# A change to a kernel

A Trainium2 kernel in Tile. Each change is traced through the code before it is run; then its result is given, and at the end why.

## The inputs

From the reference program:

~~~python
kernel_name = 'mk_decoder_postln_d1_seqx_r4_360cb6'
~~~

The reference program's inputs, by name, type and shape:

~~~text
x: float32 [16, 256, 512]
ctx_2048: float32 [16, 256, 512]
mask_Bx1x2048_fk1: float32 [16, 1, 512]
L0_attn_W_in_states: float32 [1024, 512]
L0_attn_W_in_gates: float32 [1024, 512]
L0_attn_conv_w: float32 [1024, 4]
L0_attn_conv_b: float32 [1024]
L0_attn_W_dt: float32 [128, 1024]
L0_attn_W_b: float32 [16, 1024]
L0_attn_W_c: float32 [16, 1024]
L0_attn_W_dtproj: float32 [1024, 128]
L0_attn_b_dtproj: float32 [1024]
L0_attn_A_log: float32 [1024, 16]
L0_attn_D: float32 [1024]
L0_attn_W_out: float32 [512, 1024]
L0_xattn_Wq: float32 [256, 256]
L0_xattn_bq: float32 [256]
L0_xattn_Wk: float32 [256, 256]
L0_xattn_bk: float32 [256]
L0_xattn_Wv: float32 [256, 256]
L0_xattn_bv: float32 [256]
L0_ffn_w_gate_up: float32 [4096, 512]
L0_ffn_w_down: float32 [512, 2048]
~~~

## The kernel

This version passes the check below. Parts that the changes do not touch are left out, as marked.

~~~python
import heapq
from contextlib import ExitStack
import concourse.bass as bass
import concourse.tile as tile
from concourse import mybir
from concourse.masks import make_identity
from concourse._compat import with_exitstack
F32 = mybir.dt.float32
F32R = mybir.dt.float32r
BF16 = mybir.dt.bfloat16
FP8 = mybir.dt.float8e4
AF = mybir.ActivationFunctionType
ALU = mybir.AluOpType
AX = mybir.AxisListType
PSUM = bass.MemoryType.PSUM
DRAM = bass.MemoryType.DRAM
P = 128
L = 256
H = 512
DI = 1024
NS = 16
NDT = DI // P
NH = 16
HD = 16
F = 2048
G = 2
NEG = 1000000.0
DSC = 0.25
MAGIC = 12582912.0
LN_EPS = 1e-5
Q_EPS = 1e-5
KROWS = 64
R0 = 2
RM = R0 + 3 * HD
UB = 4
BANKS = {"lg": 1, "mm": 1, "sc": 3}
VW = HD + 1
NB4 = 4
DB = P // NB4
HB = 6
PTB = 2
QKB = 4
WB = 2
DRB = 4
NSL = 32
PREP = -23.0
WSTAT, WQ0, WQ1 = -21.0, 2.0, 2.0
SOFT = -9.3
GATE = (21.4, 23.2, 27.6, 31.4)
OUTP = (25.2, 34.2)
ATT = 41.0
GLEAD = 4.0
WLEAD = (15.0, 7.0)
SLAG = 6
NORM = 82.5
FFN = 91.0
@with_exitstack
def decoder_kernel(ctx, tc, x, xT, ctx_in, mask, winT, wdtT, wbcT, wdpT, woutT, dvec, wqkvT, bqk, bv, wguT, wdnT, out):
    nc = tc.nc
    NB = x.shape[0]
    cp = ctx.enter_context(tc.tile_pool(name="const", bufs=1))
    mp = ctx.enter_context(tc.tile_pool(name="mamba", bufs=1))
    ap_ = ctx.enter_context(tc.tile_pool(name="attn", bufs=1))
    ps = ctx.enter_context(tc.tile_pool(name="ps", bufs=1, space=PSUM))
    dr = ctx.enter_context(tc.tile_pool(name="dram", bufs=1, space=DRAM))
    uid = [0]
    def nm(s):
        uid[0] += 1
        return f"{s}_{uid[0]}"
    def after(later, earlier, sync=False):
        k = mybir.DependencyClass.Sync if sync else mybir.DependencyClass.NoSync
        tc.add_manual_dep(later.ins, earlier.ins.name, mybir.DependencyInfo(k, mybir.DependencyReason.DATA), reason="order")
    def const(shape, dt, s):
        return cp.tile(shape, dt, tag=s, name=s)
    def mt(tag, shape, bufs, dt=F32):
        return mp.tile(shape, dt, tag=tag, name=nm(tag), bufs=bufs)
    def at(tag, shape, bufs, dt=F32):
        return ap_.tile(shape, dt, tag=tag, name=nm(tag), bufs=bufs)
    def qf(shape, dt=F32):
        return ap_.tile(shape, dt, tag="qf", name=nm("qf"), bufs=2)
    heap = []
    now = [0.0]
    def at_time(t, f):
        uid[0] += 1
        heapq.heappush(heap, (t, uid[0], f))
    def defer(dt, f):
        at_time(now[0] + dt, f)
    def wload(src, tag="wr", bufs=3, dt=F32):
        w = mp.tile(list(src.shape), dt, tag=tag, name=nm(tag), bufs=bufs)
        nc.sync.dma_start(out=w, in_=src)
        return w
    def mm_ps(shape, t):
        return ps.tile(shape, F32, tag=t, name=nm(t), bufs=BANKS[t])
    free = {t: [-1e9] * n for t, n in BANKS.items()}
    def chain(t, stages, tag=None, dur=0.0, n=1):
        def go():
            if tag:
                f = free[tag]
                wait = max(f[:n])
                if wait > now[0] + 1e-6:
                    at_time(wait, go)
                    return
                free[tag] = f[n:] + [now[0] + dur] * n
            for dt, fn in stages:
                if dt:
                    defer(dt, fn)
                else:
                    fn()
        at_time(t, go)
    ident = const([P, P], F32, "ident")
# ... lines 111 to 127 left out
    A = const([P, NDT, NB4, NS // NB4], F32, "A")
    for g in range(NB4):
        rep = mt("s", [P, DB, NB4], 3)
        nc.vector.tensor_copy(rep, ident[:, DB * g : DB * g + DB].unsqueeze(2).broadcast_to([P, DB, NB4]))
        p = mm_ps([P, NDT, NB4, NS // NB4], "lg")
        nc.tensor.matmul(
            p.rearrange("p t n j -> p (t n j)"), rep.rearrange("p d n -> p (d n)"), al.rearrange("p t s -> p (t s)"), start=True, stop=True
        )
        nc.vector.tensor_scalar(A[:, :, g, :], p[:, :, 0, :], place[:, 0:1], -1.0, ALU.mult, ALU.mult)
        for n in range(1, NB4):
            t = mt("tmp", [P, NDT, NS // NB4], 2)
            nc.vector.tensor_scalar(t, p[:, :, n, :], place[:, n : n + 1], -1.0, ALU.mult, ALU.mult)
            nc.vector.tensor_tensor(A[:, :, g, :], A[:, :, g, :], t, ALU.add)
    dA_t = []
    for i in range(2):
        t = ps.tile([P, 2, L], F32, tag=f"dA{i}", name=f"dA{i}", bufs=1)
        nc.vector.memset(t[:, :, 0:1], 0.0)
        dA_t.append(t)
    dA_i = [0]
    av_t = ps.tile([P, 2, L], F32, tag="av", name="av", bufs=1)
    avl = [None]
    vaug_f = const([P, 4, NH * VW + 16], F32, "vaug")
    nc.gpsimd.memset(vaug_f, 1.0)
    vaug = vaug_f[:, :, : NH * VW].rearrange("p s (h v) -> p s h v", v=VW)
    sqk_t = [dr.tile([2, NH, KROWS, H], F32, tag=f"sqk{i}", name=f"sqk{i}") for i in range(2)]
    mrow_q = dr.tile([6, NB, H], F32, tag="mrow_q", name="mrow_q")
    mrow_k = dr.tile([6, NB, H], F32, tag="mrow_k", name="mrow_k")
    wdt_t = const([P, NDT, P], F32, "wdt")
    wbc_t = const([P, NDT, 2 * NS], F32, "wbc")
    wqkv_t = const([P, 2, 768], F32, "wqkv")
    def setup_weights():
        nc.sync.dma_start(out=wdt_t, in_=wdtT)
        nc.sync.dma_start(out=wbc_t, in_=wbcT)
    bqk_t = const([P, 2, 2], F32, "bqk")
    bv_t = const([P, 256], F32, "bvt")
    def setup_mask():
        nc.sync.dma_start(out=wqkv_t, in_=wqkvT)
        nc.sync.dma_start(out=bqk_t, in_=bqk)
        nc.sync.dma_start(out=bv_t, in_=bv.broadcast_to([P, 256]))
        msk = qf([NB, 2, H])[:, 0, :]
        nc.sync.dma_start(out=msk, in_=mask.rearrange("b o t -> (b o) t"))
        g = qf([NB, 2, H])[:, 0, :]
        nc.vector.tensor_scalar(g, msk, -1.0, NEG / DSC, ALU.add, ALU.mult)
        for src, rq, rk in ((msk, (0, 1, 2), None), (g, (3, 4, 5), (0, 2, 1))):
            hi = mt("tmp", [NB, H], 2, F32R)
            nc.scalar.copy(hi, src)
            lo = mt("tmp", [NB, H], 2, F32R)
            nc.vector.tensor_tensor(lo, src, hi.bitcast(F32), ALU.subtract)
            for r, t in zip(rq, (hi, hi, lo)):
                nc.sync.dma_start(out=mrow_q[r], in_=t.bitcast(F32))
            if rk is not None:
                for r, t in zip(rk, (hi, hi, lo)):
                    nc.sync.dma_start(out=mrow_k[r], in_=t.bitcast(F32))
        o = at("pT", [KROWS, G, H], PTB)[:, 0, :]
        nc.vector.memset(o, 1.0)
        z = at("pT", [KROWS, G, H], PTB)[:, 0, :]
        nc.vector.memset(z, 0.0)
        for r, t in ((3, o), (4, z), (5, o)):
            nc.sync.dma_start(out=mrow_k[r], in_=t[0:NB, :])
        for i in range(2):
            for k, f_ in ((0, z), (1, o)):
                for r0, r1 in ((0, 2), (RM + 6, KROWS)):
                    n = r1 - r0
                    nc.sync.dma_start(
                        out=sqk_t[i][k, :, r0:r1, :].rearrange("h r t -> r h t"),
                        in_=f_[r0:r1, None, :].broadcast_to([n, NH, H]),
                    )
    gu_q = dr.tile([4, P, 2, 4 * 512], FP8, tag="gu_q", name="gu_q")
    dn_q = dr.tile([2, P, 2, 4 * 512], FP8, tag="dn_q", name="dn_q")
    wsc = const([P, 2], F32, "wsc")
    wiv = const([P, 2], F32, "wiv")
    wst = const([P, 24], F32, "wst")
    def w_load(j):
        c, r = divmod(j, 2)
        src = wguT[:, 2 * r : 2 * r + 2, c * 512 : (c + 1) * 512] if c < 8 else wdnT[:, (c - 8) * 4 + 2 * r : (c - 8) * 4 + 2 * r + 2, :]
        w = at("hq", [P, 2, 512], 4)
        nc.sync.dma_start(out=w, in_=src)
        return w
    def setup_w():
        W = {}
        def load(j):
            W[j] = w_load(j)
        def stat(j):
            nc.vector.tensor_reduce(wst[:, j : j + 1], W.pop(j), AX.XY, ALU.add, apply_absolute_value=True)
        def total():
            s2 = at("ws2", [P, 2], 1)
            nc.vector.tensor_reduce(s2[:, 0:1], wst[:, 0:16], AX.X, ALU.add)
            nc.vector.tensor_reduce(s2[:, 1:2], wst[:, 16:24], AX.X, ALU.add)
            pt = mm_ps([P, 512], "mm")
            ones = at("hq", [P, P], 4)
            nc.vector.memset(ones, 1.0)
            nc.tensor.matmul(pt[:, 0:2], ones, s2, start=True, stop=True)
            nc.vector.tensor_scalar(wsc[:, 0:1], pt[:, 0:1], 1.0 / (2 * F * H), Q_EPS, ALU.mult, ALU.max)
            nc.vector.tensor_scalar(wsc[:, 1:2], pt[:, 1:2], 1.0 / (F * H), Q_EPS, ALU.mult, ALU.max)
            nc.vector.reciprocal(wiv, wsc)
        def clip(j):
            w = W[j]
            k = 0 if j < 16 else 1
            nc.vector.tensor_scalar(w, w, wiv[:, k : k + 1], 1.0, ALU.mult, ALU.min)
            nc.vector.tensor_scalar(w, w, -1.0, MAGIC, ALU.max, ALU.add)
        def quant(j):
            c, r = divmod(j, 2)
            q = mt("fw", [P, 2, 512], 2, FP8)
            nc.scalar.activation(q, W.pop(j), AF.Identity, bias=nmag, saturate=False)
            dst = gu_q[c % 4][:, c // 4] if c < 8 else dn_q[(c - 8) // 2][:, c % 2]
            nc.sync.dma_start(out=dst[:, r * 1024 : (r + 1) * 1024], in_=q.rearrange("p a b -> p (a b)"))
        for j in range(24):
            t = WSTAT + 0.7 * j
            at_time(t - 1.3, lambda j=j: load(j))
            at_time(t, lambda j=j: stat(j))
            t = WQ0 + WQ1 * j
            at_time(t - 1.2, lambda j=j: load(j))
            at_time(t, lambda j=j: clip(j))
            at_time(t + 0.35, lambda j=j: quant(j))
        chain(WSTAT + 0.7 * 24 + 0.2, [(0, total)], "mm", 0.3)
    def layernorm(r, o, t):
        st = at("lst", [P, 2, 6], 2)
        mv = at("lmv", [P, 2, 2], 2)
        rs = at("lrs", [P, 2], 2)
        nb = at("lnb", [P, 2], 2)
        def stats(i):
            nc.vector.bn_stats(st[:, i, :], r[:, i, :])
            nc.vector.bn_aggr(mv[:, i, :], st[:, i, :])
        def small():
            nc.gpsimd.tensor_scalar(rs, mv[:, :, 1], LN_EPS, None, ALU.add)
            nc.gpsimd.tensor_tensor(rs, rs, mhalf, ALU.pow)
            nc.gpsimd.tensor_tensor(nb, mv[:, :, 0], rs, ALU.mult)
            nc.gpsimd.tensor_scalar(nb, nb, -1.0, None, ALU.mult)
        def scale(i):
            nc.scalar.activation(o[:, i, :], r[:, i, :], AF.Identity, bias=nb[:, i : i + 1], scale=rs[:, i : i + 1])
        for i in range(2):
            at_time(t + 0.2 * i, lambda i=i: stats(i))
            at_time(t + 1.0 + 0.2 * i, lambda i=i: scale(i))
        at_time(t + 0.5, small)
    S = [{} for _ in range(NB)]
    def xload(b):
        t = mt("xT", [P, 4, L], 2)
        nc.sync.dma_start(out=t, in_=xT[b].rearrange("(k p) l -> p k l", p=P))
        return t
    win_q, win_t, win_i = [], {}, [0]
    def win_next():
        if win_i[0] < len(win_q):
            _, c0, key = win_q[win_i[0]]
            win_t[key] = wload(winT[:, :, c0 : c0 + 2 * P], "win", WB)
            win_i[0] += 1
    def win_use(ps_t, xt, key):
        project(ps_t, xt, win_t.pop(key))
        defer(0.1, win_next)
    def project(ps_t, xt, ws):
        for i in range(2):
            for k in range(4):
                nc.tensor.matmul(ps_t[:, i, :], ws[:, k, i * P : (i + 1) * P], xt[:, k, :], start=k == 0, stop=k == 3)
    def prep(b):
        st = S[b]
        st["u"] = [None, None]
        T = b * NSL
        def load():
            st["xT"] = xload(b)
        def inproj(d0, t):
            V = {}
            win_q.append((t, d0 * P, (b, d0)))
            def mult():
                V["hs"] = mm_ps([P, 2, L], "lg")
                win_use(V["hs"], st["xT"], (b, d0))
            def first(i):
                if i == 0:
                    V["z"] = mt("tmp", [P, 2, L], 2)
                d = d0 + i
                nc.scalar.activation(V["z"][:, i, :], V["hs"][:, i, :], AF.Identity, bias=cw[:, d, 4:5], scale=cw[:, d, 3:4])
            def conv(i, j):
                z, hs, d, s = V["z"], V["hs"], d0 + i, 3 - j
                nc.vector.scalar_tensor_tensor(
                    z[:, i, s:], hs[:, i, : L - s], cw[:, d, j : j + 1], z[:, i, s:], ALU.mult, ALU.add
                )
            def tanh():
                nc.scalar.activation(V["hs"], V["z"], AF.Tanh)
            def silu():
                if d0 % 4 == 0:
                    st["u"][d0 // 4] = mt("u", [P, 4, L], UB)
                u = st["u"][d0 // 4][:, d0 % 4 : d0 % 4 + 2, :]
                nc.vector.scalar_tensor_tensor(u, V["hs"], 1.0, V["z"], ALU.add, ALU.mult)
            sg = [(0, mult), (1.75, tanh), (2.15, silu)]
            for i in range(2):
                sg.append((0.35 + 0.3 * i, lambda i=i: first(i)))
                for j in (2, 1, 0):
                    sg.append((0.7 + 0.5 * i + 0.15 * (2 - j), lambda i=i, j=j: conv(i, j)))
            chain(t, sg, "lg", 2.3)
        def dt_load():
            st["wdp"] = wload(wdpT, "wr", 1)
        def time_step():
            p = mm_ps([P, 512], "mm")
            for d in range(NDT):
                nc.tensor.matmul(p[:, :L], wdt_t[:, d, :], st["u"][d // 4][:, d % 4, :], start=d == 0, stop=d == NDT - 1)
            def store():
                st["ts"] = mt("ts", [P, L], 1)
                nc.scalar.copy(st["ts"], p[:, :L])
            defer(0.4, store)
        def bc():
            p2 = mm_ps([P, 512], "mm")
            for d in range(NDT):
                nc.tensor.matmul(p2[:32, :L], wbc_t[:, d, :], st["u"][d // 4][:, d % 4, :], start=d == 0, stop=d == NDT - 1)
            def store():
                bc = mt("bc", [32, L], 1)
                nc.scalar.copy(bc, p2[:32, :L])
                st["bcd"] = dr.tile([2 * NS, L], F32, tag="bcd", name=nm("bcd"), bufs=2)
                nc.scalar.dma_start(out=st["bcd"], in_=bc)
            defer(0.4, store)
        def bcast(k, o):
            t = mt(k, [P, NS // NB4, L], 2)
            src = st["bcd"][o : o + NS, :].rearrange("(n j) l -> n (j l)", n=NB4)
            nc.sync.dma_start(out=t, in_=src[None].broadcast_to([DB, NB4, NS // NB4 * L]))
            st[k] = t
        def softplus(hf, t):
            V = {}
            ds = (4 * hf, 4 * hf + 2)
            def mult(d):
                V["p", d] = mm_ps([P, 2, L], "mm")
                for i in range(2):
                    nc.tensor.matmul(V["p", d][:, i, :], st["wdp"][:, (d + i) * P : (d + i + 1) * P], st["ts"], start=True, stop=True)
            def bias(d):
                sp = mt("s", [P, 2, 2, L], 3)
                V["sp", d] = sp
                V["X", d], V["e", d] = sp[:, :, 0, :], sp[:, :, 1, :]
                for i in range(2):
                    nc.scalar.activation(V["X", d][:, i, :], V["p", d][:, i, :], AF.Identity, bias=dv[:, d + i, 6:7])
            def absv(d):
                nc.scalar.activation(V["e", d], V["X", d], AF.Abs)
                nc.scalar.activation(V["e", d], V["e", d], AF.Exp, scale=-1.0)
            def ln():
                V["ln"] = mt("s", [P, 2, 2, L], 3)
                for i, d in enumerate(ds):
                    nc.scalar.activation(V["ln"][:, i], V["e", d], AF.Ln, bias=1.0)
            def one(d):
                V["t"] = mm_ps([P, 2, L], "lg")
                nc.scalar.activation(V["t"], V["e", d], AF.Identity, bias=1.0)
            def rest(d):
                t, X, e = V["t"], V["X", d], V["e", d]
                nc.vector.scalar_tensor_tensor(t, t, 1.0, e, ALU.subtract, ALU.subtract)
                nc.vector.scalar_tensor_tensor(t, X, 0.0, t, ALU.max, ALU.subtract)
            def sums(d):
                t, e = V["t"], V["e", d]
                nc.vector.tensor_tensor(t, t, V["ln"][:, d // 2 % 2], ALU.add)
                nc.vector.tensor_tensor(e, t, st["u"][d // 4][:, d % 4 : d % 4 + 2, :], ALU.mult)
            def store(d):
                nc.scalar.copy(V["X", d], V["t"])
                if d == 0:
                    st["dtd"] = dr.tile([NDT, P, 2, L], F32, tag="dtd", name=nm("dtd"), bufs=3)
                q = st["dtd"][d : d + 2].rearrange("d p k l -> p d (k l)")
                nc.scalar.dma_start(out=q, in_=V["sp", d].rearrange("p d k l -> p d (k l)"))
            def two(d):
                sg = [(0, one), (0.25, rest), (0.6, sums), (0.9, store)]
                chain(now[0], [(dt, lambda f=f: f(d)) for dt, f in sg], "lg", 1.0)
            def lns():
                ln()
                for i, d in enumerate(ds):
                    at_time(now[0] + 0.3 + 1.1 * i, lambda d=d: two(d))
            def one_by_one(i):
                d = ds[i]
                sg = [(0, lambda: mult(d)), (0.45, lambda: bias(d)), (1.0, lambda: absv(d))]
                if i == 0:
                    sg.append((0.6, lambda: one_by_one(1)))
                else:
                    sg.append((1.5, lns))
                chain(now[0], sg, "mm", 0.6)
            at_time(t, lambda: one_by_one(0))
        at_time(T + PREP - 3, load)
        for d in range(0, NDT, 2):
            inproj(d, T + PREP + 3.25 * d / 2)
        t = PREP + 3.25 * 3 + 2.6
        chain(T + t, [(0, time_step)], "mm", 0.5)
        chain(T + t + 0.5, [(0, bc), (1.2, lambda: bcast("B", 0)), (2.0, lambda: bcast("C", NS))], "mm", 0.5)
        at_time(T + t + 0.5, dt_load)
        softplus(0, T + SOFT)
        softplus(1, T + SOFT + 9)
    def scan(b):
        st = S[b]
        H_ = {}
        def fetch(k):
            d, g = divmod(k, NB4)
            t = mt("dtr", [P, 2, L], DRB)
            src = st["dtd"][d, DB * g : DB * g + DB].rearrange("c k l -> c (k l)")
            nc.sync.dma_start(out=t, in_=src.unsqueeze(1).broadcast_to([DB, NB4, 2 * L]))
            st[("dtr", k)] = t
        def first(k):
            H_[k] = mt("h", [P, NS // NB4, L], HB)
            nc.gpsimd.tensor_tensor(H_[k], st["B"], st[("dtr", k)][:, None, 1].broadcast_to([P, NS // NB4, L]), ALU.mult)
        def decay(k, h2):
            d, g = divmod(k, NB4)
            for i in range(2):
                j = 2 * h2 + i
                nc.scalar.activation(dA_t[h2][:, i, 1:], st[("dtr", k)][:, 0, 1:], AF.Exp, scale=A[:, d, g, j : j + 1])
        def run(k, h2):
            seg = H_[k][:, 2 * h2 : 2 * h2 + 2, :].rearrange("p n l -> p (n l)")
            nc.vector.tensor_tensor_scan(seg, dA_t[h2].rearrange("p n l -> p (n l)"), seg, 0.0, ALU.mult, ALU.add)
        def weigh(k):
            st["hC"] = nc.gpsimd.tensor_tensor(H_[k], H_[k], st["C"], ALU.mult)
        def sums(d):
            st["red"] = red = mm_ps([P, 512], "mm")
            for j in range(NS // NB4):
                for g in range(NB4):
                    m = nc.tensor.matmul(
                        red[DB * g : DB * g + DB, :L], sel, H_[4 * d + g][:, j, :], start=j == 0, stop=j == NS // NB4 - 1, tile_position=(0, DB * g)
                    )
                    if j == 0 and g < NB4 - 1:
                        after(m, st["hC"], True)
        def skip(d):
            u = st["u"][d // 4][:, d % 4, :]
            nc.vector.scalar_tensor_tensor(u, u, dv[:, d, 5:6], st["red"][:, :L], ALU.mult, ALU.add)
        for k in range(NSL):
            t = b * NSL + k
            at_time(t - 3.85, lambda k=k: fetch(k))
            at_time(t - 0.75, lambda k=k: first(k))
            for h2 in range(2):
                at_time(t - 0.6 + 0.5 * h2, lambda k=k, h2=h2: decay(k, h2))
                at_time(t + 0.5 * h2, lambda k=k, h2=h2: run(k, h2))
            at_time(t + 0.8, lambda k=k: weigh(k))
            if k % NB4 == NB4 - 1:
                chain(t + 1.25, [(0, lambda k=k: sums(k // NB4)), (0.5, lambda k=k: skip(k // NB4))], "mm", 0.6)
    def attn(b):
        st = S[b]
        sqk = sqk_t[b % 2]
        T = b * NSL
        def load():
            st["ctx"] = wload(ctx_in[b].rearrange("(k p) t -> p k t", p=P), "wr", 1)
            st["ms"] = at("ms", [P, 4], 2)
            nc.sync.dma_start(out=st["ms"], in_=mask[b, 0].rearrange("(k p) -> p k", p=P))
            st["mb"] = at("mb", [P, H], 1)
            nc.sync.dma_start(out=st["mb"], in_=mask[b].broadcast_to([P, H]))
            st["so"] = dr.tile([NH, 2, 32, L], F32, tag="so", name=nm("so"), bufs=2)
            st["sr"] = dr.tile([NH, H], F32, tag="sr", name=nm("sr"), bufs=2)
        def mask_rows():
            for k, src in ((0, mrow_q), (1, mrow_k)):
                nc.sync.dma_start(
                    out=sqk[k, :, RM : RM + 6, :],
                    in_=src[:, b, :][None].broadcast_to([NH, 6, H]),
                )
        def qkproj(m, side, t):
            V = {}
            def mult():
                V["p"] = mm_ps([P, 512], "mm")
                for k in range(2):
                    src = st["x1"] if side == 0 else st["ctx"]
                    nc.tensor.matmul(V["p"], wqkv_t[:, k, 256 * side + m * P : 256 * side + (m + 1) * P], src[:, k, :], start=k == 0, stop=k == 1)
            def bias():
                p = V["p"]
                nc.vector.scalar_tensor_tensor(p, p, bqk_t[:, m, side : side + 1], st["mb"], ALU.add, ALU.mult)
            def hi():
                V["t"] = qf([P, 2, H], F32R)
                nc.scalar.copy(V["t"][:, 0, :], V["p"])
            def lo():
                nc.vector.tensor_tensor(V["t"][:, 1, :], V["p"], V["t"][:, 0, :].bitcast(F32), ALU.subtract)
            def store(s0, n):
                dst = sqk[side, m * 8 : m * 8 + 8, R0:RM, :].rearrange("h (d s) t -> h d s t", s=3)[:, :, s0 : s0 + n, :]
                nc.sync.dma_start(out=dst.rearrange("h d s t -> h d (s t)"), in_=V["t"][:, 0:n, :].rearrange("p s t -> p (s t)").bitcast(F32))
            sg = [(0, mult), (0.3, bias), (0.5, hi), (0.7, lo)]
            for s0, n in ((0, 2), (2, 1)) if side == 0 else ((1, 2), (0, 1)):
                sg.append((1.0, lambda s0=s0, n=n: store(s0, n)))
            chain(t, sg, "mm", 0.85)
        def vproj(s, t):
            V = {}
            def mult():
                V["p"] = mm_ps([P, 256], "mm")
                for k in range(2):
                    nc.tensor.matmul(V["p"], st["ctx"][:, k, s * P : (s + 1) * P], wqkv_t[:, k, 512:768], start=k == 0, stop=k == 1)
            def add():
                nc.vector.tensor_tensor(
                    vaug[:, s, :, 0:HD], V["p"].rearrange("p (h d) -> p h d", h=NH), bv_t.rearrange("p (h d) -> p h d", h=NH), ALU.add
                )
            def scale():
                v = vaug[:, s, :, 0:HD]
                nc.scalar.mul(v, v, st["ms"][:, s : s + 1])
            chain(t, [(0, mult), (0.3, add), (0.55, scale)], "mm", 0.4)
        def gated(d0, t):
            V = {}
            def load():
                st["xTg"] = xload(b)
            def mult():
                V["g"] = mm_ps([P, 2, L], "lg")
                win_use(V["g"], st["xTg"], (b, DI + d0))
            def tanh():
                V["t"] = mt("tmp", [P, 2, L], 2)
                nc.scalar.activation(V["t"], V["g"], AF.Tanh, scale=0.5)
            def silu():
                nc.vector.scalar_tensor_tensor(V["g"], V["t"], 1.0, V["g"], ALU.add, ALU.mult)
            def gate():
                u = st["u"][d0 // 4][:, d0 % 4 : d0 % 4 + 2, :]
                nc.vector.scalar_tensor_tensor(u, u, 0.5, V["g"], ALU.mult, ALU.mult)
            win_q.append((t, DI + d0 * P, (b, DI + d0)))
            if d0 == 0:
                at_time(t - GLEAD, load)
            w = 1.2 if d0 < 6 else 2.5
            chain(t, [(0, mult), (0.65, tanh), (1.0, silu), (w, gate)], "lg", w + 0.15)
        def outproj_load():
            xn = at("xres", [P, 2, H], 3)
            nc.sync.dma_start(out=xn, in_=x[b].rearrange("(k p) h -> p k h", p=P))
            st["x1"] = xn
        def wout_load(hf):
            st[("wout", hf)] = wload(woutT[:, 4 * hf : 4 * hf + 4, :], "wout", 1)
        def outproj(hf, lt, t):
            V = {}
            def mult():
                V["p"] = mm_ps([P, 512], "mm")
                for i in range(4):
                    nc.tensor.matmul(V["p"], st["u"][hf][:, i, lt * P : (lt + 1) * P], st[("wout", hf)][:, i, :], start=i == 0, stop=i == 3)
            def add():
                nc.vector.tensor_tensor(st["x1"][:, lt, :], V["p"], st["x1"][:, lt, :], ALU.add)
            chain(t, [(0, mult), (0.45, add)], "mm", 0.6)
        def fetch(g):
            t = ap_.tile([P, 2, H], F32, tag="qk", name=nm("qk"), bufs=QKB)
            nc.sync.dma_start(out=t, in_=sqk[:, 2 * g : 2 * g + 2].rearrange("s h r t -> (h r) s t"))
            st[("QS", g)] = (t[:, 0, :], t[:, 1, :])
            st[("mx", g)] = at("mx", [P, G, 4], 3)
        def score(lhs, rhs, j, c):
            rows = slice(KROWS * j, KROWS * (j + 1))
            p = mm_ps([P, 512], "sc")
            nc.tensor.matmul(
                p, lhs[rows, c * P : (c + 1) * P].bitcast(F32R), rhs[rows, :].bitcast(F32R), start=True, stop=True
            )
            return p
        def maxima(g, t):
            V = {}
            def split():
                V["d"] = dr.tile([2 * G, 4, P], F32, tag="mxd", name=nm("mxd"), bufs=3)
                mx = st[("mx", g)]
                V["l"] = ml = at("ml", [P, G, 2, 4], 2, F32R)
                nc.gpsimd.tensor_scalar(ml[:, :, 0, :], mx, -1.0, None, ALU.mult)
                nc.gpsimd.tensor_tensor(mx, mx, ml[:, :, 0, :].bitcast(F32), ALU.add)
                nc.gpsimd.tensor_scalar(ml[:, :, 1, :], mx, -1.0, None, ALU.mult)
            def flip():
                V["p"] = mm_ps([P, 512], "mm")
                nc.tensor.transpose(V["p"][: G * 8, :P], V["l"].rearrange("p a b c -> p (a b c)").bitcast(F32), ident)
            def store():
                m = at("mhl", [G * 8, P], 2)
                nc.scalar.copy(m, V["p"][: G * 8, :P])
                nc.scalar.dma_start(out=V["d"].rearrange("r c p -> (r c) p"), in_=m)
            def load():
                nc.sync.dma_start(out=st[("QS", g)][0][KROWS - 2 : KROWS + 2, :], in_=V["d"].rearrange("r c p -> r (c p)"))
            at_time(t, split)
            chain(t + 0.25, [(0, flip), (0.25, store), (0.9, load)], "mm", 0.4)
        def first_pass(g, c, t):
            V = {}
            def mult():
                QS, KS = st[("QS", g)]
                V["p"] = [score(QS, KS, j, c) for j in range(G)]
            def top():
                for j in range(G):
                    nc.vector.tensor_reduce(st[("mx", g)][:, j, c : c + 1], V["p"][j], AX.X, ALU.max)
            chain(t, [(0, mult), (0.22, top)], "sc", 0.4, 2)
        def second_pass(g, c, t):
            V = {}
            def mult():
                QS, KS = st[("QS", g)]
                V["p"] = [score(KS, QS, j, c) for j in range(G)]
            def exp():
                V["e"] = at("pT", [P, G, H], PTB)
                for j in range(G):
                    V["x"] = nc.scalar.activation(V["e"][:, j, :], V["p"][j], AF.Exp, scale=DSC)
            def values():
                av = av_t[:, g % 2, :]
                for j in range(G):
                    for t in range(2):
                        k = 2 * j + t
                        c0 = (G * g + j) * VW
                        m = nc.tensor.matmul(
                            av[32 * k : 32 * k + 32, :],
                            vaug_f[:, c, c0 : c0 + 32],
                            V["e"][:, j, t * L : (t + 1) * L],
                            start=c == 0,
                            stop=c == 3,
                            tile_position=(0, 32 * k),
                        )
                        if j < G - 1:
                            after(m, V["x"], True)
            def store():
                o = at("o", [P, L], 2)
                nc.scalar.copy(o, av_t[:, g % 2, :])
                dst = st["so"][G * g : G * g + G].rearrange("h t r l -> (h t r) l")
                nc.scalar.dma_start(out=dst, in_=o)
            sg = [(0, mult), (0.15, exp), (0.6, values)]
            if c == 3:
                sg.append((0.9, store))
            chain(t + 0.5, sg, "sc", 0.4, 2)
# ... lines 610 to 621 left out
        def norm_scale():
            rc = at("rc", [P, 64], 1)
            nc.vector.reciprocal(rc, st["sm"])
            nc.gpsimd.tensor_tensor(rc, rc, st["mr"], ALU.mult)
            defer(0.3, lambda: nc.sync.dma_start(out=st["sr"].rearrange("h (a e) -> (h a) e", a=8), in_=rc))
        def norm_load():
            for m in range(2):
                nc.sync.dma_start(out=st["no"][m][:, 1, :], in_=st["sr"][8 * m : 8 * m + 8, :][:, None, :].broadcast_to([8, HD, H]))
        def norm(m):
            x1 = st["x1"]
            oc, rb = (st["no"][m][:, k, :] for k in range(2))
            nc.gpsimd.tensor_tensor(oc, oc, rb, ALU.mult)
            nc.gpsimd.tensor_tensor(x1[:, m, :], oc, x1[:, m, :], ALU.add)
        def norm_end():
            layernorm(st["x1"], st["x1"], now[0])
            st["x2"] = st["x1"]
        for i in range(4):
            gated(2 * i, T + GATE[i])
        for hf in range(2):
            at_time(T + OUTP[hf] - WLEAD[hf], lambda hf=hf: wout_load(hf))
            for lt in range(2):
                outproj(hf, lt, T + OUTP[hf] + 0.7 * lt)
        at_time(T + OUTP[0] - 3, outproj_load)
        at_time(T + OUTP[1] - 1, load)
        at_time(T + OUTP[1], mask_rows)
        for m in range(2):
            qkproj(m, 1, T + OUTP[1] + 2.4 + 0.7 * m)
            qkproj(m, 0, T + ATT - 3.1 + 0.6 * m)
        at_time(T + OUTP[1] + 1.3, lambda: layernorm(st["x1"], st["x1"], now[0]))
        for g in range(NH // G):
            at_time(T + ATT + 4 * g - 1.0 if g == 0 else T + ATT + 4 * g - 3.6, lambda g=g: fetch(g))
            for c in range(4):
                t = T + ATT + 4 * g + c
                first_pass(g, c, t)
                second_pass(g, c, t + SLAG)
            maxima(g, T + ATT + 4 * g + 4.0)
        for s in range(4):
            vproj(s, T + ATT + SLAG - 1.6 + s)
        for dt, f in (
            (0.9, norm_sums), (1.9, norm_scale), (2.9, norm_load), (4.0, lambda: norm(0)), (4.5, lambda: norm(1)), (5.2, norm_end),
        ):
            at_time(T + NORM + dt, f)
    def ffn(b):
        st = S[b]
        T = b * NSL + FFN
        def quant_in(k):
            x2 = st["x2"]
            if k == 0:
                st["ax"], st["rx"] = at("fax", [P, 2], 1), at("frx", [P, 2], 1)
                nc.vector.tensor_reduce(st["ax"], x2, AX.X, ALU.max, apply_absolute_value=True)
            ax, rx = st["ax"], st["rx"]
            if k == 1:
                nc.gpsimd.tensor_scalar(ax, ax, Q_EPS, None, ALU.max)
                cc = at("fcc", [P, 2], 2)
                nc.gpsimd.tensor_scalar(cc, ax, wsc[:, 0:1], 1.0 / 127.0, ALU.mult, ALU.mult)
# ... lines 677 to 689 left out
        def flip_in(k):
            p = mm_ps([P, 512], "sc")
            for t in range(2):
                nc.tensor.transpose(p[:, t * P : (t + 1) * P], st["xq"][:, t, k * P : (k + 1) * P], ident)
            defer(0.25, lambda: nc.scalar.activation(st["xqT"][:, k, :], p[:, :L], AF.Identity, bias=nmag))
        def up_load(c):
            st[("wu", c)] = wload(gu_q[c].rearrange("p k (a b) -> p k a b", a=4), "fw", 2, FP8)
        def up(t, c, t0):
            V = {}
            def mult(k):
                V[k] = mm_ps([P, 512], "sc")
                for i in range(4):
                    nc.tensor.matmul(V[k], st["xqT"][:, i, t * P : (t + 1) * P], st[("wu", c)][:, k, i, :], start=i == 0, stop=i == 3)
            def tanh():
                if c == 0 and t == 0:
                    st["hq"] = [[None, None], [None, None]]
                if c % 2 == 0:
                    st["hq"][t][c // 2] = at("hq", [P, 2, 512], 4)
                V["h"] = st["hq"][t][c // 2][:, c % 2, :]
                nc.scalar.activation(V["h"], V[0], AF.Tanh, scale=st["hc"][:, t : t + 1])
            def silu():
                nc.vector.scalar_tensor_tensor(V["h"], V["h"], 1.0, V[0], ALU.add, ALU.mult)
            def prod():
                nc.vector.tensor_tensor(V["h"], V["h"], V[1], ALU.mult)
            chain(t0, [(0, lambda: mult(0)), (0.3, tanh), (0.5, silu)], "sc", 0.65)
            chain(t0 + 0.45, [(0, lambda: mult(1)), (0.4, prod)], "sc", 0.55)
        def quant_h(t, k):
            if k < 2:
                if k == 0:
                    st[("am2", t)] = at("fam2", [P, 2], 2)
                nc.vector.tensor_reduce(st[("am2", t)][:, k : k + 1], st["hq"][t][k], AX.XY, ALU.max, apply_absolute_value=True)
            if k == 2:
                am = at("fam", [P, 1], 1)
                nc.vector.tensor_reduce(am, st[("am2", t)], AX.X, ALU.max)
                c2 = st["c2"][:, t : t + 1]
                nc.vector.tensor_scalar(am, am, c2, Q_EPS, ALU.mult, ALU.max)
                sh = at("fsh", [P, 1], 2)
                nc.vector.reciprocal(sh, am)
                nc.vector.tensor_scalar(sh, sh, c2, 127.0, ALU.mult, ALU.mult)
                od = at("fod", [P, 1], 2)
                nc.vector.tensor_scalar(od, am, wsc[:, 1:2], 1.0 / 127.0, ALU.mult, ALU.mult)
                st[("od", t)], st[("sh", t)] = od, sh
            if k > 2:
                hb = st["hq"][t][k - 3]
                nc.scalar.activation(hb, hb, AF.Identity, bias=pmag, scale=st[("sh", t)])
        def flip(t, q):
            if q == 0:
                st[("hT", t)] = mt("s", [P, 16, P], 3, BF16)
            p = mm_ps([P, 512], "sc")
            for i in range(4):
                nc.tensor.transpose(p[:, i * P : (i + 1) * P], st["hq"][t][q // 2][:, q % 2, i * P : (i + 1) * P], ident)
            dst = st[("hT", t)][:, 4 * q : 4 * q + 4, :].rearrange("p a b -> p (a b)")
            defer(0.3, lambda: nc.scalar.activation(dst, p, AF.Identity, bias=nmag))
        def down_load(q):
            st[("wd", q)] = wload(dn_q[q].rearrange("p k (a b) -> p (k a) b", a=4), "fw", 2, FP8)
        def down(t):
            hT = st[("hT", t)]
            p = mm_ps([P, 512], "lg")
            for q in range(4):
                for i in range(4):
                    nc.tensor.matmul(p, hT[:, 4 * q + i, :], st[("wd", q // 2)][:, q % 2 * 4 + i, :], start=q + i == 0, stop=q == 3 and i == 3)
            def add():
                x2 = st["x2"]
                nc.vector.scalar_tensor_tensor(x2[:, t, :], p, st[("od", t)], x2[:, t, :], ALU.mult, ALU.add)
                if t == 1:
                    defer(0.3, fin)
            defer(1.1, add)
        def fin():
            layernorm(st["x2"], st["x2"], now[0])
            defer(1.8, lambda: nc.sync.dma_start(out=out[b].rearrange("(k p) h -> p k h", p=P), in_=st["x2"]))
        for k, dt in enumerate((0, 0.4, 0.8, 1.1)):
            at_time(T + dt, lambda k=k: quant_in(k))
        for k in range(4):
            chain(T + 1.6 + 0.5 * k, [(0, lambda k=k: flip_in(k))], "sc", 0.4)
            at_time(T + 4 + 2.5 * k - (2.0 if k < 2 else 2.4), lambda k=k: up_load(k))
            for t in range(2):
                up(t, k, T + 4 + 2.5 * k + 1.25 * t)
        E = T + 14
        for q in range(2):
            at_time(E + 0.2 * q, lambda q=q: down_load(q))
        for t in range(2):
            for k, dt in enumerate((0, 0.25, 0.5, 0.8, 1.05)):
                at_time(E + 2.2 * t + dt, lambda t=t, k=k: quant_h(t, k))
            for q in range(4):
                chain(E + 1.1 + 2.2 * t + 0.45 * q, [(0, lambda t=t, q=q: flip(t, q))], "sc", 0.45)
        chain(E + 3.3, [(0, lambda: down(0))], "lg", 1.3)
        chain(E + 5.5, [(0, lambda: down(1))], "lg", 1.3)
    at_time(PREP - 1, setup_weights)
    at_time(2.0, setup_mask)
    setup_w()
    for b in range(NB):
        prep(b)
        scan(b)
        attn(b)
        ffn(b)
    win_q.sort()
    for i in range(WB):
        at_time(PREP - 3 + 0.1 * i, win_next)
    with tc.manual_schedule():
        while heap:
            now[0], _, f = heapq.heappop(heap)
            f()
def _layout(v):
    import numpy as np
    def tile_k(w):
        k, m = w.shape
        return np.ascontiguousarray(w.reshape(k // P, P, m).transpose(1, 0, 2))
# ... lines 797 to 799 left out
    dvec = np.concatenate(
        [
            v["L0_attn_conv_w"],
            v["L0_attn_conv_b"][:, None],
            v["L0_attn_D"][:, None],
            v["L0_attn_b_dtproj"][:, None],
            v["L0_attn_A_log"],
        ],
# ... lines 808 to 828 left out
def _build(v):
# ... lines 830 to 833 left out
    for name, a in _layout(v):
        a = np.ascontiguousarray(a)
        arrays[f"in_{name}"] = a
        args.append(nc.dram_tensor(f"in_{name}", a.shape, mybir.dt.from_np(a.dtype), kind="ExternalInput").ap())
    args.append(nc.dram_tensor("out_0", v["x"].shape, F32, kind="ExternalOutput").ap())
# ... lines 839 to 841 left out
def kernel(**inputs):
    import numpy as np
    from concourse.bass_utils import run_bass_kernel_spmd
    v = {k: np.asarray(a) for k, a in inputs.items()}
    nc, arrays = _build(v)
    r = run_bass_kernel_spmd(nc, [arrays], core_ids=[0])
    return r.results[0]["out_0"]
~~~

## The check

Each version is built for the chip and then run in the instruction-level simulator with its race detector on. The run must end, and the outputs must be finite and agree with the reference within bounds. A version can fail by a data race, a semaphore race, a deadlock, NaN or inf, wrong values, a read of memory that it has not written, or a refusal by the build. The simulator fills memory that was never written with NaN and refuses most reads of bytes that still belong to an earlier tile. Tile gives a tile its slot at its first write; tiles of one tag take their slots in the order in which the code first writes them, while other ready work may be reordered; a deadlock over slots is found when the kernel is built.

## Change 1, to the kernel above

~~~diff
--- before.py
+++ after.py
@@ -29,9 +29,9 @@
 MAGIC = 12582912.0
 LN_EPS = 1e-5
 Q_EPS = 1e-5
-KROWS = 64
-R0 = 2
-RM = R0 + 3 * HD
+RM = 6 * HD
+RX = RM + 9
+KR = RX + 3
 UB = 4
 BANKS = {"lg": 1, "mm": 1, "sc": 3}
 VW = HD + 1
@@ -48,10 +48,10 @@
 SOFT = -9.3
 GATE = (21.4, 23.2, 27.6, 31.4)
 OUTP = (25.2, 34.2)
-ATT = 41.0
+ATT = 40.4
 GLEAD = 4.0
 WLEAD = (15.0, 7.0)
-SLAG = 6
+SLAG = 8
 NORM = 82.5
 FFN = 91.0
 @with_exitstack
@@ -149,9 +149,10 @@
     vaug_f = const([P, 4, NH * VW + 16], F32, "vaug")
     nc.gpsimd.memset(vaug_f, 1.0)
     vaug = vaug_f[:, :, : NH * VW].rearrange("p s (h v) -> p s h v", v=VW)
-    sqk_t = [dr.tile([2, NH, KROWS, H], F32, tag=f"sqk{i}", name=f"sqk{i}") for i in range(2)]
-    mrow_q = dr.tile([6, NB, H], F32, tag="mrow_q", name="mrow_q")
-    mrow_k = dr.tile([6, NB, H], F32, tag="mrow_k", name="mrow_k")
+    sqk_t = [dr.tile([NH, RM, 2, H], BF16, tag=f"sqk{i}", name=f"sqk{i}") for i in range(2)]
+    mrow = dr.tile([NB, KR - RM, 2, H], BF16, tag="mrow", name="mrow")
+    ident_b = const([P, P], BF16, "ident_b")
+    nc.vector.tensor_copy(ident_b, ident)
     wdt_t = const([P, NDT, P], F32, "wdt")
     wbc_t = const([P, NDT, 2 * NS], F32, "wbc")
     wqkv_t = const([P, 2, 768], F32, "wqkv")
@@ -168,30 +169,25 @@
         nc.sync.dma_start(out=msk, in_=mask.rearrange("b o t -> (b o) t"))
         g = qf([NB, 2, H])[:, 0, :]
         nc.vector.tensor_scalar(g, msk, -1.0, NEG / DSC, ALU.add, ALU.mult)
-        for src, rq, rk in ((msk, (0, 1, 2), None), (g, (3, 4, 5), (0, 2, 1))):
-            hi = mt("tmp", [NB, H], 2, F32R)
-            nc.scalar.copy(hi, src)
-            lo = mt("tmp", [NB, H], 2, F32R)
-            nc.vector.tensor_tensor(lo, src, hi.bitcast(F32), ALU.subtract)
-            for r, t in zip(rq, (hi, hi, lo)):
-                nc.sync.dma_start(out=mrow_q[r], in_=t.bitcast(F32))
-            if rk is not None:
-                for r, t in zip(rk, (hi, hi, lo)):
-                    nc.sync.dma_start(out=mrow_k[r], in_=t.bitcast(F32))
-        o = at("pT", [KROWS, G, H], PTB)[:, 0, :]
-        nc.vector.memset(o, 1.0)
-        z = at("pT", [KROWS, G, H], PTB)[:, 0, :]
-        nc.vector.memset(z, 0.0)
-        for r, t in ((3, o), (4, z), (5, o)):
-            nc.sync.dma_start(out=mrow_k[r], in_=t[0:NB, :])
-        for i in range(2):
-            for k, f_ in ((0, z), (1, o)):
-                for r0, r1 in ((0, 2), (RM + 6, KROWS)):
-                    n = r1 - r0
-                    nc.sync.dma_start(
-                        out=sqk_t[i][k, :, r0:r1, :].rearrange("h r t -> r h t"),
-                        in_=f_[r0:r1, None, :].broadcast_to([n, NH, H]),
-                    )
+        for src, rq, rk in ((msk, ((0, 3, 5), (1, 4), (2,)), None), (g, ((6,), (7,), (8,)), ((0, 1, 2), (3, 4), (5,)))):
+            r = src
+            for k in range(3):
+                part = mt("tmp", [NB, 2, H], 2, BF16)[:, 0, :]
+                nc.scalar.copy(part, r)
+                for row in rq[k]:
+                    nc.sync.dma_start(out=mrow[:, row, 0, :], in_=part)
+                if rk is not None:
+                    for row in rk[k]:
+                        nc.sync.dma_start(out=mrow[:, row, 1, :], in_=part)
+                if k < 2:
+                    d = at("pT", [NB, G, H], PTB)[:, 0, :]
+                    nc.vector.tensor_tensor(d, r, part, ALU.subtract)
+                    r = d
+        for k, v in ((0, 0.0), (1, 1.0)):
+            c = mt("tmp", [NB, 2, H], 2, BF16)[:, 0, :]
+            nc.vector.memset(c, v)
+            for row in range(6 if k else 9, 12):
+                nc.sync.dma_start(out=mrow[:, row, k, :], in_=c)
     gu_q = dr.tile([4, P, 2, 4 * 512], FP8, tag="gu_q", name="gu_q")
     dn_q = dr.tile([2, P, 2, 4 * 512], FP8, tag="dn_q", name="dn_q")
     wsc = const([P, 2], F32, "wsc")
@@ -306,6 +302,8 @@
                     st["u"][d0 // 4] = mt("u", [P, 4, L], UB)
                 u = st["u"][d0 // 4][:, d0 % 4 : d0 % 4 + 2, :]
                 nc.vector.scalar_tensor_tensor(u, V["hs"], 1.0, V["z"], ALU.add, ALU.mult)
+                if d0 == NDT - 2:
+                    states()
             sg = [(0, mult), (1.75, tanh), (2.15, silu)]
             for i in range(2):
                 sg.append((0.35 + 0.3 * i, lambda i=i: first(i)))
@@ -393,10 +391,9 @@
         at_time(T + PREP - 3, load)
         for d in range(0, NDT, 2):
             inproj(d, T + PREP + 3.25 * d / 2)
-        t = PREP + 3.25 * 3 + 2.6
-        chain(T + t, [(0, time_step)], "mm", 0.5)
-        chain(T + t + 0.5, [(0, bc), (1.2, lambda: bcast("B", 0)), (2.0, lambda: bcast("C", NS))], "mm", 0.5)
-        at_time(T + t + 0.5, dt_load)
+        def states():
+            chain(now[0] + 0.3, [(0, time_step), (0.5, dt_load)], "mm", 0.5)
+            chain(now[0] + 0.8, [(0, bc), (1.2, lambda: bcast("B", 0)), (2.0, lambda: bcast("C", NS))], "mm", 0.5)
         softplus(0, T + SOFT)
         softplus(1, T + SOFT + 9)
     def scan(b):
@@ -455,34 +452,33 @@
             nc.sync.dma_start(out=st["mb"], in_=mask[b].broadcast_to([P, H]))
             st["so"] = dr.tile([NH, 2, 32, L], F32, tag="so", name=nm("so"), bufs=2)
             st["sr"] = dr.tile([NH, H], F32, tag="sr", name=nm("sr"), bufs=2)
-        def mask_rows():
-            for k, src in ((0, mrow_q), (1, mrow_k)):
-                nc.sync.dma_start(
-                    out=sqk[k, :, RM : RM + 6, :],
-                    in_=src[:, b, :][None].broadcast_to([NH, 6, H]),
-                )
         def qkproj(m, side, t):
             V = {}
             def mult():
-                V["p"] = mm_ps([P, 512], "mm")
+                V["p"] = mm_ps([P, 512], "mm" if side == 0 else "lg")
                 for k in range(2):
                     src = st["x1"] if side == 0 else st["ctx"]
                     nc.tensor.matmul(V["p"], wqkv_t[:, k, 256 * side + m * P : 256 * side + (m + 1) * P], src[:, k, :], start=k == 0, stop=k == 1)
             def bias():
                 p = V["p"]
                 nc.vector.scalar_tensor_tensor(p, p, bqk_t[:, m, side : side + 1], st["mb"], ALU.add, ALU.mult)
-            def hi():
-                V["t"] = qf([P, 2, H], F32R)
-                nc.scalar.copy(V["t"][:, 0, :], V["p"])
-            def lo():
-                nc.vector.tensor_tensor(V["t"][:, 1, :], V["p"], V["t"][:, 0, :].bitcast(F32), ALU.subtract)
-            def store(s0, n):
-                dst = sqk[side, m * 8 : m * 8 + 8, R0:RM, :].rearrange("h (d s) t -> h d s t", s=3)[:, :, s0 : s0 + n, :]
-                nc.sync.dma_start(out=dst.rearrange("h d s t -> h d (s t)"), in_=V["t"][:, 0:n, :].rearrange("p s t -> p (s t)").bitcast(F32))
-            sg = [(0, mult), (0.3, bias), (0.5, hi), (0.7, lo)]
-            for s0, n in ((0, 2), (2, 1)) if side == 0 else ((1, 2), (0, 1)):
-                sg.append((1.0, lambda s0=s0, n=n: store(s0, n)))
-            chain(t, sg, "mm", 0.85)
+            def part(k):
+                if k == 0:
+                    V["t"] = qf([P, 4, H], BF16)
+                nc.scalar.copy(V["t"][:, k, :], V["p"])
+            def rest(k):
+                o = V["p"] if k == 0 else V["t"][:, 2, :]
+                nc.vector.tensor_tensor(o, V["p"], V["t"][:, k, :], ALU.subtract)
+            def store(r0, n, k):
+                dst = sqk[m * 8 : m * 8 + 8, :, side, :].rearrange("h (d s) t -> (h d) s t", s=6)[:, r0 : r0 + n, :]
+                src = V["t"][:, 0:n, :] if side == 0 else V["t"][:, k : k + 1, :].broadcast_to([P, n, H])
+                nc.sync.dma_start(out=dst, in_=src)
+                if side == 0 and m == 1 and r0 == 0:
+                    fetch(0)
+            sg = [(0, mult), (0.3, bias), (0.45, lambda: part(0)), (0.6, lambda: rest(0)), (0.75, lambda: part(1)), (0.88, lambda: rest(1))]
+            for r0, n, k in ((5, 1, 0), (3, 2, 0), (0, 3, 0)) if side == 0 else ((0, 3, 0), (3, 2, 1), (5, 1, 2)):
+                sg.append((1.2, lambda r0=r0, n=n, k=k: store(r0, n, k)))
+            chain(t, sg, "mm" if side == 0 else "lg", 1.0)
         def vproj(s, t):
             V = {}
             def mult():
@@ -533,42 +529,42 @@
                 nc.vector.tensor_tensor(st["x1"][:, lt, :], V["p"], st["x1"][:, lt, :], ALU.add)
             chain(t, [(0, mult), (0.45, add)], "mm", 0.6)
         def fetch(g):
-            t = ap_.tile([P, 2, H], F32, tag="qk", name=nm("qk"), bufs=QKB)
-            nc.sync.dma_start(out=t, in_=sqk[:, 2 * g : 2 * g + 2].rearrange("s h r t -> (h r) s t"))
-            st[("QS", g)] = (t[:, 0, :], t[:, 1, :])
+            t = ap_.tile([KR, G, 2, H], BF16, tag="qk", name=nm("qk"), bufs=QKB)
+            v = t.rearrange("r h s t -> r h (s t)")
+            nc.sync.dma_start(out=v[RM:], in_=mrow[b].rearrange("r s t -> r (s t)")[:, None, :].broadcast_to([KR - RM, G, 2 * H]))
+            nc.sync.dma_start(out=v[:RM], in_=sqk[G * g : G * g + G].rearrange("h r s t -> r h (s t)"))
+            st[("QS", g)] = t
             st[("mx", g)] = at("mx", [P, G, 4], 3)
-        def score(lhs, rhs, j, c):
-            rows = slice(KROWS * j, KROWS * (j + 1))
+        def score(g, side, j, c):
+            qk = st[("QS", g)]
             p = mm_ps([P, 512], "sc")
-            nc.tensor.matmul(
-                p, lhs[rows, c * P : (c + 1) * P].bitcast(F32R), rhs[rows, :].bitcast(F32R), start=True, stop=True
-            )
+            nc.tensor.matmul(p, qk[:, j, side, c * P : (c + 1) * P], qk[:, j, 1 - side, :], start=True, stop=True)
             return p
         def maxima(g, t):
             V = {}
             def split():
-                V["d"] = dr.tile([2 * G, 4, P], F32, tag="mxd", name=nm("mxd"), bufs=3)
+                V["d"] = dr.tile([G, 3, 4, P], BF16, tag="mxd", name=nm("mxd"), bufs=3)
                 mx = st[("mx", g)]
-                V["l"] = ml = at("ml", [P, G, 2, 4], 2, F32R)
-                nc.gpsimd.tensor_scalar(ml[:, :, 0, :], mx, -1.0, None, ALU.mult)
-                nc.gpsimd.tensor_tensor(mx, mx, ml[:, :, 0, :].bitcast(F32), ALU.add)
-                nc.gpsimd.tensor_scalar(ml[:, :, 1, :], mx, -1.0, None, ALU.mult)
+                V["l"] = ml = at("ml", [P, G, 3, 4], 2, BF16)
+                for k in range(3):
+                    nc.gpsimd.tensor_scalar(ml[:, :, k, :], mx, -1.0, None, ALU.mult)
+                    if k < 2:
+                        nc.gpsimd.tensor_tensor(mx, mx, ml[:, :, k, :], ALU.add)
             def flip():
                 V["p"] = mm_ps([P, 512], "mm")
-                nc.tensor.transpose(V["p"][: G * 8, :P], V["l"].rearrange("p a b c -> p (a b c)").bitcast(F32), ident)
+                nc.tensor.matmul(V["p"][: G * 12, :P], V["l"].rearrange("p a b c -> p (a b c)"), ident_b, start=True, stop=True)
             def store():
-                m = at("mhl", [G * 8, P], 2)
-                nc.scalar.copy(m, V["p"][: G * 8, :P])
-                nc.scalar.dma_start(out=V["d"].rearrange("r c p -> (r c) p"), in_=m)
+                m = at("mhl", [G * 12, P], 2, BF16)
+                nc.scalar.copy(m, V["p"][: G * 12, :P])
+                nc.scalar.dma_start(out=V["d"].rearrange("h r c p -> (h r c) p"), in_=m)
             def load():
-                nc.sync.dma_start(out=st[("QS", g)][0][KROWS - 2 : KROWS + 2, :], in_=V["d"].rearrange("r c p -> r (c p)"))
+                nc.sync.dma_start(out=st[("QS", g)][RX:KR, :, 0, :], in_=V["d"].rearrange("h r c p -> r h (c p)"))
             at_time(t, split)
-            chain(t + 0.25, [(0, flip), (0.25, store), (0.9, load)], "mm", 0.4)
+            chain(t + 0.4, [(0, flip), (0.25, store), (0.9, load)], "mm", 0.4)
         def first_pass(g, c, t):
             V = {}
             def mult():
-                QS, KS = st[("QS", g)]
-                V["p"] = [score(QS, KS, j, c) for j in range(G)]
+                V["p"] = [score(g, 0, j, c) for j in range(G)]
             def top():
                 for j in range(G):
                     nc.vector.tensor_reduce(st[("mx", g)][:, j, c : c + 1], V["p"][j], AX.X, ALU.max)
@@ -576,8 +572,7 @@
         def second_pass(g, c, t):
             V = {}
             def mult():
-                QS, KS = st[("QS", g)]
-                V["p"] = [score(KS, QS, j, c) for j in range(G)]
+                V["p"] = [score(g, 1, j, c) for j in range(G)]
             def exp():
                 V["e"] = at("pT", [P, G, H], PTB)
                 for j in range(G):
@@ -643,13 +638,13 @@
                 outproj(hf, lt, T + OUTP[hf] + 0.7 * lt)
         at_time(T + OUTP[0] - 3, outproj_load)
         at_time(T + OUTP[1] - 1, load)
-        at_time(T + OUTP[1], mask_rows)
         for m in range(2):
-            qkproj(m, 1, T + OUTP[1] + 2.4 + 0.7 * m)
-            qkproj(m, 0, T + ATT - 3.1 + 0.6 * m)
+            qkproj(m, 1, T + OUTP[1] + 1.2 + 1.05 * m)
+            qkproj(m, 0, T + 37.4 + 0.6 * m)
         at_time(T + OUTP[1] + 1.3, lambda: layernorm(st["x1"], st["x1"], now[0]))
         for g in range(NH // G):
-            at_time(T + ATT + 4 * g - 1.0 if g == 0 else T + ATT + 4 * g - 3.6, lambda g=g: fetch(g))
+            if g:
+                at_time(T + ATT + 4 * g - 3.6, lambda g=g: fetch(g))
             for c in range(4):
                 t = T + ATT + 4 * g + c
                 first_pass(g, c, t)
@@ -753,7 +748,7 @@
                 nc.vector.scalar_tensor_tensor(x2[:, t, :], p, st[("od", t)], x2[:, t, :], ALU.mult, ALU.add)
                 if t == 1:
                     defer(0.3, fin)
-            defer(1.1, add)
+            defer(0.8, add)
         def fin():
             layernorm(st["x2"], st["x2"], now[0])
             defer(1.8, lambda: nc.sync.dma_start(out=out[b].rearrange("(k p) h -> p k h", p=P), in_=st["x2"]))
@@ -772,8 +767,8 @@
                 at_time(E + 2.2 * t + dt, lambda t=t, k=k: quant_h(t, k))
             for q in range(4):
                 chain(E + 1.1 + 2.2 * t + 0.45 * q, [(0, lambda t=t, q=q: flip(t, q))], "sc", 0.45)
-        chain(E + 3.3, [(0, lambda: down(0))], "lg", 1.3)
-        chain(E + 5.5, [(0, lambda: down(1))], "lg", 1.3)
+        chain(E + 3.3, [(0, lambda: down(0))], "lg", 1.0)
+        chain(E + 5.5, [(0, lambda: down(1))], "lg", 1.0)
     at_time(PREP - 1, setup_weights)
     at_time(2.0, setup_mask)
     setup_w()
@@ -785,7 +780,7 @@
     win_q.sort()
     for i in range(WB):
         at_time(PREP - 3 + 0.1 * i, win_next)
-    with tc.manual_schedule():
+    with tc.manual_schedule(engines={mybir.EngineType.SP,mybir.EngineType.Pool}):
         while heap:
             now[0], _, f = heapq.heappop(heap)
             f()
~~~

### Trace

1. The diff, hunk by hunk.
   - Constants: `RM=96`, `RX=105`, `KR=108` replace `KROWS`/`R0`. `ATT` becomes 40.4 and `SLAG` becomes 8.
   - DRAM: `sqk_t` becomes `[NH,96,2,H]` BF16, and one `mrow` `[NB,12,2,H]` BF16 replaces two tiles; `ident_b`, in the SBUF pool `const`, is new.
   - `setup_mask` makes three-way bf16 splits in tags `tmp` and `pT`.
   - `silu` calls `states()`, which replaces the fixed-time `time_step`/`bc`/`dt_load` (bank `mm`, tag `wr`).
   - `qkproj`: side 1 moves to bank `lg`; there are three bf16 parts in `qf`, new stores, and `fetch(0)` after the last one.
   - `fetch`, `score`, `maxima` and both passes use a `[108,G,2,H]` BF16 `qk` tile.
   - `down` holds `lg` for 1.0 and adds at 0.8.
   - `manual_schedule` names only SP and Pool.

2. Are all `mrow` rows written?
   - Side 0: the mask parts go to (0,3,5), (1,4), (2), the `g` parts to 6, 7, 8, and zeros to `range(9,12)`.
   - Side 1: the `g` parts go to (0,1,2), (3,4), (5), and ones to `range(6,12)`.
   - So 12 of 12 rows exist on each side. Rows 0..5 pair as m0g0, m1g0, m2g0, m0g1, m1g1, m0g2. Rows 6..8 give g times 1. This is the old mask·g + g, with a finer split.
   - -4e6 fits three 8-bit mantissas.

3. Split tiles in `setup_mask`. At k=0, `d0 = src - part0`. At k=1, part1 copies d0 and `d1 = d0 - part1` goes to the second `pT` slot. At k=2, part2 copies d1. Two `pT` slots suffice, because d0's last reader is the subtract that writes d1. The next source needs d0's slot only after that. `tmp` is `[NB,2,H]` BF16, 2048 B, equal to `[P,2,L]` F32. At time 2.0 batch 0's inproj is over and batch 1's starts at 9, so no other `tmp` use interleaves.

4. `qkproj` values. `part(0)` rounds p and `rest(0)` leaves p - t0 in PSUM as fp32. `part(1)` rounds that, and `rest(1)` writes the remainder to `t[:,2]`. Each subtract has one PSUM and one SBUF input, which suits VectorE, and the PSUM write is 4-byte. The bf16 output lands in SBUF. Side 0 rows 0..5 hold q0,q1,q2,q0,q1,q0; side 1 rows hold k0,k0,k0,k1,k1,k2. The dropped products are about 2^-24 relative. The `(h d)` merge is valid, since the h stride is 96 rows, which is 16 times the d stride of 6. Both DMA sides are [128,n,512]. All 96 rows per head are written.

5. Does `fetch(0)` come after every store of its heads in the traced order?
   - On `mm` around T+36: scan sums of batch b+1 hold 36.25–36.85, and batch b-1's g=6 flip at 36.8 is pushed to 36.85–37.25. So m=0 starts at 37.4 and runs to 38.4.
   - m=1 moves from 38.0 to 38.4. Its stores fall at 39.6, and `r0 == 0` is the third of three at one time with ascending uid, so `fetch(0)` follows all of them.
   - Side 1 on `lg`: softplus `two` holds 34.7–35.7. m=0 runs 35.7–36.7, the second `two` 36.7–37.7, and m=1 37.7–38.7 with stores at 38.9. That precedes 39.6.
   - The first pass starts at 40.4, so `st[("QS", 0)]` exists by then. The layernorm scales end near 36.7, before the side 0 matmul at 37.4.

6. `lg` lifetimes: the `qkproj` tile's last PSUM read is at 0.88, below the hold of 1.0. `down`'s add at 0.8 is below 1.0. The next inproj comes at T+41. No tile's successor is written in the trace before its last reader.

7. `states()`: can `ts` or `wdp` be missing at softplus? For batch b+2, `down` pushes the last inproj on `lg` to about T+50.85, so `silu` falls at 53.0, `time_step` at 53.3, `ts` at 53.7 and `dt_load` at 53.8. Softplus begins at 54.7. `u` for d0=6 is written in `silu` before the call. `dt_load` reuses the single `wr` slot, whose `ctx` was last read by `vproj` s=3 at T+49.8. The order holds, with about 0.9 to spare.

8. `fetch` and the scores. `v[RM:]` takes [12,2,1024] from `mrow` and `v[:RM]` takes [96,2,1024]. All 108 partitions are filled before any score. `qk[:, j, side, chunk]` is [108,128] and the rhs is [108,512], so the output is one 2 KiB bank. A `qk` slot is 2·2·512·2 = 4096 B, the old size. Slot reuse: g's second pass ends near 4g+11.9 and fetch(g+4) is at 4g+12.4. It is close, but any lateness would need to exceed half a unit, and in that case Tile orders the write behind the old tile's readers. On the PE side those readers do not depend on the new fetch.

9. `maxima`. `ml` [P,G,3,4] flattens to 24 columns, and the matmul with `ident_b` gives [24,128], exact for bf16. The DRAM tile is (h r c) p and the load takes it as r h (c p) into rows 105..107, side 0. Those meet ones in `mrow` side 1 rows 9..11. Rows are zero in the first pass and -max in the second, as needed. The loop's Pool operations read the partitions they wrote, so the Trainium skill's cross-core Pool hazard does not apply. Flip at +4.4 and load at +5.3 precede the second pass at +8.5.

10. `vaug` across batches: batch b's g=7 values for chunk c fall near T+77.5+c, and batch b+1's `vproj` add near T+79.1+c. The margin is 1.6, unaltered by `SLAG` since both use it. The FFN flips on `sc` end near 77.65 and cost tenths. `av_t` is stored at about T+80.8, before norm at 83.4.

11. Releasing PE, ACT and DVE from manual order. Both halves of `av_t` lie in one bank, and the Trainium skill's PSUM page says a first matmul clears the bits of the whole bank × quadrant. Could g+1's `start=c==0` pass g's `stop=c==3`? `values` needs its `pT` tile, and `pT` tiles are first written in code order with two slots. So g's c=3 likely becomes ready no later, and comes earlier in code. The manual edges make the first head's matmuls wait for the last exp, so a chunk's matmuls become ready together. `project`'s two groups share inputs and keep order the same way. The scan's `dA_t` and `av_t` reads remain tile dependencies. Any cycle would need the traced order to be infeasible; steps 5 to 8 show last uses before reuse.

12. Space: `qf`, `qk` and `pT` are unchanged, `ident_b` adds 256 B per partition, and `ml` and `mhl` stay small. `norm_sums` and parts of `quant_in`, `_layout` and `_build` are left out, so nothing is claimed of them.

13. Weighing. No row is unwritten, no product is mispaired and no slot order is inverted. The riskiest new access is `fetch(0)`'s read of `sqk`, closed by `if side == 0 and m == 1 and r0 == 0` on the last store. Some doubt stays with the freed PE order in the `av_t` bank. The forecast is that the version passes.

Verdict before the run: it passes the check (chance of passing: 77 in 100).

### Result

The version passed the check. It also gave the right result on a Trainium2 chip.

## Why change 1 passed

A near version produced NaN or inf:

~~~text
NonfiniteError: sqk0_154 has 98304 nan elements, 50%
~~~

From that version to this one (the hunks that bear on the fault; 4 others are left out):

~~~diff
--- before.py
+++ after.py
@@ -49,5 +49,5 @@
 GATE = (21.4, 23.2, 27.6, 31.4)
 OUTP = (25.2, 34.2)
-ATT = 41.0
+ATT = 40.4
 GLEAD = 4.0
 WLEAD = (15.0, 7.0)
@@ -455,13 +456,14 @@
             V = {}
             def mult():
-                V["p"] = mm_ps([P, 512], "mm")
+                V["p"] = mm_ps([P, 512], "mm" if side == 0 else "lg")
                 for k in range(2):
                     src = st["x1"] if side == 0 else st["ctx"]
                     nc.tensor.matmul(V["p"], wqkv_t[:, k, 256 * side + m * P : 256 * side + (m + 1) * P], src[:, k, :], start=k == 0, stop=k == 1)
-                V["t"] = qf([P, 4, H], BF16)
             def bias():
                 p = V["p"]
                 nc.vector.scalar_tensor_tensor(p, p, bqk_t[:, m, side : side + 1], st["mb"], ALU.add, ALU.mult)
             def part(k):
+                if k == 0:
+                    V["t"] = qf([P, 4, H], BF16)
                 nc.scalar.copy(V["t"][:, k, :], V["p"])
             def rest(k):
@@ -472,8 +474,10 @@
                 src = V["t"][:, 0:n, :] if side == 0 else V["t"][:, k : k + 1, :].broadcast_to([P, n, H])
                 nc.sync.dma_start(out=dst, in_=src)
+                if side == 0 and m == 1 and r0 == 0:
+                    fetch(0)
             sg = [(0, mult), (0.3, bias), (0.45, lambda: part(0)), (0.6, lambda: rest(0)), (0.75, lambda: part(1)), (0.88, lambda: rest(1))]
             for r0, n, k in ((5, 1, 0), (3, 2, 0), (0, 3, 0)) if side == 0 else ((0, 3, 0), (3, 2, 1), (5, 1, 2)):
                 sg.append((1.2, lambda r0=r0, n=n, k=k: store(r0, n, k)))
-            chain(t, sg, "mm", 1.0)
+            chain(t, sg, "mm" if side == 0 else "lg", 1.0)
         def vproj(s, t):
             V = {}
@@ -636,9 +640,10 @@
         at_time(T + OUTP[1] - 1, load)
         for m in range(2):
-            qkproj(m, 1, T + OUTP[1] + 2.4 + 0.7 * m)
-            qkproj(m, 0, T + ATT - 3.1 + 0.6 * m)
+            qkproj(m, 1, T + OUTP[1] + 1.2 + 1.05 * m)
+            qkproj(m, 0, T + 37.4 + 0.6 * m)
         at_time(T + OUTP[1] + 1.3, lambda: layernorm(st["x1"], st["x1"], now[0]))
         for g in range(NH // G):
-            at_time(T + ATT + 4 * g - 1.0 if g == 0 else T + ATT + 4 * g - 3.6, lambda g=g: fetch(g))
+            if g:
+                at_time(T + ATT + 4 * g - 3.6, lambda g=g: fetch(g))
             for c in range(4):
                 t = T + ATT + 4 * g + c
~~~

The riskiest point is `fetch(0)`, whose DMA reads both sides of two heads from `sqk`. The rule, from the code, is that this read must be written after the stores that fill those bytes. The call inside `store`, under `if side == 0 and m == 1 and r0 == 0`, keeps that order: it follows the last side 0 store at T+39.6, and side 1's stores come at T+38.9.

In the near version `fetch(0)` had a fixed time, `T + ATT - 1.0` = T+40.0 with ATT 41.0, and all four projections shared "mm", each holding it for 1.0. Batch b+1's scan sums hold "mm" until T+36.85. Side 1 then takes 36.85–37.85 and 37.85–38.85, so side 0 m=0 starts at 38.85 and stores at 40.05. The fetch is therefore traced 0.05 before the stores of heads 0 to 7.

The message fits: `sqk[0:2]` has 2·96·2·512 = 196608 elements, and one side is 98304, exactly 50%. That it is side 0 in batch 0 is likely; the message names only the buffer. In the passing version side 1 moved to "lg", which frees "mm", and the fetch is tied to the store, so a delay on "mm" moves both together.

The trace in hindsight. Step 5 decided it: it replayed both banks, and its 37.4, 38.4, 39.6 and 38.9 recount correctly. Step 7's 50.85, 53.0, 53.3 and 53.8 also hold.

Step 10 is false in "The FFN flips on `sc` end near 77.65": 77.65 is the last flip's requested start (73 + 1.1 + 2.2 + 1.35), and its hold of 0.45 runs to 78.10. The conclusion about `vaug` survives.

Step 11 partly guesses at how Tile orders the released engines. The pass settles that doubt about the `av_t` bank for this build, and the stated chip result agrees. The left-out lines that step 12 names were not leaned on.

To carry over. When a DRAM buffer is filled and fetched at separately scheduled times, replay the bank waits that delay the stores and check that the fetch is still written after the last store of the bytes it reads.
